# A change to a kernel

A Trainium2 kernel in raw Bass for eight cores. Each change is traced through the code before it is run; then its result is given, and at the end why.

## The inputs

From the reference program:

~~~python
kernel_name = 'mk_sandwich_d1_jaxref_4096_2bb5d5'
def setup_inputs(seed: int = 0):
    np.random.seed(seed)
    _w = jnp.asarray
    def _L0_attn_setup():
        import jax, jax.numpy as jnp
        import numpy as np
        B, S, HID = (1, 2048, 4096)
        H, HK, D = (32, 8, 128)
        L = D // 4
        key = jax.random.key(seed)
        ks = jax.random.split(key, 7)
        s = 0.02
        return {'hidden_states': jax.random.normal(ks[0], (B, S, HID), jnp.float32), 'Wq': jax.random.normal(ks[1], (H * D, HID), jnp.float32) * s, 'Wk_down': jax.random.normal(ks[2], (HK * L, HID), jnp.float32) * s, 'Wv_down': jax.random.normal(ks[3], (HK * L, HID), jnp.float32) * s, 'Wk_up': jax.random.normal(ks[4], (HK * D, HK * L), jnp.float32) * s, 'Wv_up': jax.random.normal(ks[5], (HK * D, HK * L), jnp.float32) * s, 'Wo': jax.random.normal(ks[6], (HID, H * D), jnp.float32) * s}
    _L0_attn_in = _L0_attn_setup()
    def _L0_ffn_setup():
        import jax, jax.numpy as jnp
        import numpy as np
        R = 16
        NUM_EXPERTS = 8
        TOP_K = 2
        LORA_ALPHA = 32
        SCALING = LORA_ALPHA / R
        key = jax.random.key(seed)
        ks = jax.random.split(key, 6)
        d_in, d_out = (4096, 4096)
        x = jax.random.normal(ks[0], (4, 2048, d_in), dtype=jnp.float32)
        W_base = jax.random.normal(ks[1], (d_out, d_in), dtype=jnp.float32) * 0.02
        b_base = jax.random.normal(ks[2], (d_out,), dtype=jnp.float32) * 0.02
        W_router = jax.random.normal(ks[3], (NUM_EXPERTS, d_in), dtype=jnp.float32) * 0.01
        A = jax.random.normal(ks[4], (NUM_EXPERTS, R, d_in), dtype=jnp.float32) * 0.02
        B = jax.random.normal(ks[5], (NUM_EXPERTS, d_out, R), dtype=jnp.float32) * 0.02
        return {'x': x, 'W_base': W_base, 'b_base': b_base, 'W_router': W_router, 'A': A, 'B': B}
    _L0_ffn_in = _L0_ffn_setup()
    _d = {
        "L0_attn_hidden_states": _L0_attn_in["hidden_states"],
        "L0_attn_Wq": _L0_attn_in["Wq"],
        "L0_attn_Wk_down": _L0_attn_in["Wk_down"],
        "L0_attn_Wv_down": _L0_attn_in["Wv_down"],
        "L0_attn_Wk_up": _L0_attn_in["Wk_up"],
        "L0_attn_Wv_up": _L0_attn_in["Wv_up"],
        "L0_attn_Wo": _L0_attn_in["Wo"],
        "L0_ffn_W_base": _L0_ffn_in["W_base"],
        "L0_ffn_b_base": _L0_ffn_in["b_base"],
        "L0_ffn_W_router": _L0_ffn_in["W_router"],
        "L0_ffn_A": _L0_ffn_in["A"],
        "L0_ffn_B": _L0_ffn_in["B"],
    }
    _x0 = _d["L0_attn_hidden_states"]
    _d["L0_attn_hidden_states"] = jax.random.normal(jax.random.fold_in(jax.random.key(seed), 1), (4, 2048, 4096), dtype=_x0.dtype)
    del _x0
    return _d
~~~

## The kernel

This version passes the check below. Parts that the changes do not touch are left out, as marked.

~~~python
import numpy as np
import ml_dtypes
import concourse.bass as bass
import concourse.mybir as mybir
from concourse.bass_utils import run_bass_kernel_spmd
from contextlib import ExitStack
F32 = mybir.dt.float32
BF16 = mybir.dt.bfloat16
I32 = mybir.dt.int32
AF = mybir.ActivationFunctionType
ALU = mybir.AluOpType
AX = mybir.AxisListType
AP = bass.AP
NPBF = ml_dtypes.bfloat16
D = 4096
S = 2048
HK, H, DH = 8, 32, 128
EPS = 1e-5
ISQ = float(1.0 / np.sqrt(128.0))
NSLOT = 12
class Sem:
    def __init__(self, handle):
        self.h, self.n = handle, 0
class Queue:
    def __init__(self, sem):
        self.sem, self.jobs, self.passed = sem, [], {}
    def _waits(self, tokens):
        need = {}
        for tok in tokens:
            if tok is not None and self.passed.get(tok[0], 0) < tok[1]:
                self.passed[tok[0]] = tok[1]
                need[tok[0]] = tok[1]
        return list(need.items())
    def do(self, fn, *after, tell=True):
        waits = self._waits(after)
        if tell:
            self.sem.n += 1
        self.jobs.append((waits, fn, (self.sem, 1) if tell else None))
        return (self.sem, self.sem.n) if tell else None
    def dma(self, fn, sem, *after):
        waits = self._waits(after)
        sem.n += 16
        self.jobs.append((waits, fn, (sem, 16)))
        return (sem, sem.n)
    def wait(self, *after):
        self.jobs.append((self._waits(after), None, None))
    def emit(self, eng):
        for waits, fn, sig in self.jobs:
# ... lines 49 to 54 left out
def head_units():
    units = []
    for half in range(2):
        for i in range(4 * half + 4):
            q0 = 512 * half + max(0, i - 4 * half) * 128
            n = 512 * (half + 1) - q0
            diag = i >= 4 * half
            if n > 256:
                units.append((half, [(i, 0, q0, n, 0, diag)]))
                units.append((half, [(i, 1, q0, n, 0, diag)]))
            else:
                units.append((half, [(i, 0, q0, n, 0, diag), (i, 1, q0, n, n, diag)]))
    return units
class Program:
    def __init__(self):
# ... lines 70 to 72 left out
        ext = lambda n, s, d=F32, k="ExternalInput": nc.dram_tensor(n, s, d, kind=k).ap()
# ... lines 74 to 86 left out
        self.x2_h = nc.dram_tensor("x2_spill", [1024, D], BF16, kind="Internal").ap()
        base = 16512
        X, K, W, M = base, base + 65536, base + 139776, base + 188928
        M2, C = M + 16384, M + 20480
        at = lambda n, cols, d, off: nc.alloc_sbuf_tensor_at(n, [128, cols], d, offset=off)
        self.XO = at("XO", 32768, BF16, X)
        self.AU = at("AU", 32768, BF16, X)
        self.FU = at("FU", 32768, BF16, X)
        self.XT = at("XT", 32768, BF16, K)
        self.WKU = at("WKU", 4096, BF16, K)
        self.SQ = at("SQ", 4096, BF16, K + 65536)
        self.KV = at("KV", 9 * 4096, BF16, K)
        self.AT = at("AT", 32768, BF16, K)
        self.X3T = at("X3T", 32768, BF16, K)
        self.WRA = at("WRA", 4352, BF16, K + 65536)
# ... lines 102 to 104 left out
        self.TMP = at("TMP", 2048, F32, M)
        self.QT = at("QT", 3072, BF16, M)
        self.QSQ = at("QSQ", 1024, BF16, M + 6144)
        self.RSTD = at("RSTD", 1024, F32, M + 8192)
        self.MEAN = at("MEAN", 512, F32, M + 12288)
        self.RSO = at("RSO", 512, F32, M + 14336)
        self.REC = at("REC", 1024, F32, M + 12288)
        self.STG = at("STG", 3072, F32, M)
        self.HWT = at("HWT", 1024, BF16, M + 12288)
        self.HWR = at("HWR", 512, BF16, M + 14336)
        self.SML = at("SML", 256, F32, M + 15360)
        self.MSQ = at("MSQ", 512, F32, M2)
        self.PRB = at("PRB", 2048, BF16, M2)
        self.BT = at("BT", 2048, BF16, M2)
        self.SQS = at("SQS", 1024, BF16, M2 + 2048)
        self.ID = at("ID", 128, BF16, C)
        self.MSK = at("MSK", 256, BF16, C + 256)
        self.ONE = at("ONE", 128, BF16, C + 768)
        self.BN = at("BN", 384, F32, C + 1024)
        self.ST = at("ST", 208, F32, C + 2560)
        self.PP = [self.stack.enter_context(nc.psum_tensor(f"ps{i}", [128, 1024], F32)) for i in range(4)]
        sem = lambda n: Sem(self.stack.enter_context(nc.semaphore(n)))
        self.PE, self.ACT, self.DVE, self.POOL, self.SP = (
            Queue(sem(n)) for n in ("s_pe", "s_act", "s_dve", "s_pool", "s_sp"))
# ... lines 129 to 138 left out
        self.landed = []
        self.free = {b: () for b in range(8)}
    def bk(self, b, off=0, n=512, rows=128):
        return self.PP[b // 2][0:rows, 512 * (b % 2) + off:512 * (b % 2) + off + n]
    def st(self, c, n=1):
        return self.ST[:, c:c + n]
    def next_unit(self, *after):
        n = self.unit
        if n >= 192:
            return
        self.unit += 1
        src = (self.wq_h, self.wo_h, self.wb_h)[n // 64][n % 64]
        slot = n % NSLOT
        self.landed.append(self.POOL.dma(
            lambda e: e.dma_start(out=self.RING[:, 2048 * slot:2048 * (slot + 1)], in_=src),
            self.ring_sem[slot], *after))
    def rsqrt_steps(self, v, y, t, *after):
        DVE = self.DVE
# ... lines 157 to 169 left out
    def consts(self):
        SP, DVE = self.SP, self.DVE
        SP.dma(lambda e: e.dma_start(out=self.ID[:], in_=self.id_h[:]), self.cst_sem)
        self.cst = SP.dma(lambda e: e.dma_start(out=self.MSK[:], in_=self.msk_h[:]), self.cst_sem)
        self.ones = DVE.do(lambda e: e.memset(self.ONE[:], 1.0))
        self.eps = DVE.do(lambda e: e.memset(self.st(0), EPS))
    def phase_a(self):
        PE, ACT, DVE, POOL = self.PE, self.ACT, self.DVE, self.POOL
        wkv_tok, x_tok, issued = [], {}, []
        def pace():
            return issued[-8] if len(issued) >= 8 else None
        def load_wkv(q):
            wkv_tok.append(POOL.dma(
                lambda e: e.dma_start(out=self.RING[:, 2048 * q:2048 * (q + 1)], in_=self.wkv_h[q]),
                self.ring_sem[q], pace()))
            issued.append(wkv_tok[-1])
        def x_place(s, q):
            t = self.XO if s < 2 else self.XT
            return t, 16384 * (s % 2) + 2048 * q
        def load_x(s, q):
            t, off = x_place(s, q)
            x_tok[s, q] = POOL.dma(lambda e: e.dma_start(out=t[:, off:off + 2048], in_=self.xt_h[8 * s + q]),
                                   self.x_sem[8 * s + q], pace())
            issued.append(x_tok[s, q])
# ... lines 194 to 196 left out
        sq_tok, sq_used, kv_tok = {}, {}, {}
        def square(s, q):
            t, off = x_place(s, q)
            n = 8 * s + q
            half = 2048 * (n % 2)
            sq_tok[n] = ACT.do(lambda e: e.activation(out=self.SQ[:, half:half + 2048], in_=t[:, off:off + 2048],
                                                      func=AF.Square), x_tok[s, q], sq_used.get(n - 2))
# ... lines 204 to 213 left out
        def sum_unit(s, q):
            t, off = x_place(s, q)
            b = 4 + 2 * (s % 2)
            for i in range(4):
                PE.do(lambda e, i=i: e.matmul(out=self.bk(b), lhsT=self.ONE[:], rhs=t[:, off + 512 * i:off + 512 * (i + 1)],
                                              start=(q == 0 and i == 0), stop=(q == 7 and i == 3)),
                      self.ones, *(self.free[b] if q == 0 else ()), tell=False)
# ... lines 221 to 242 left out
        self.centred = None
# ... lines 244 to 281 left out
        for s in range(4):
# ... lines 283 to 297 left out
            if s == 2:
                for k in range(2):
                    self.wku_tok = POOL.dma(lambda e, k=k: e.dma_start(out=self.WKU[:, 2048 * k:2048 * (k + 1)],
                                                                       in_=self.wku_h[k]), self.wku_sem, tok)
        self.lat = lat_done[-1]
    def q_mm(self, h, n, banks):
        ic, half = n // 2, n % 2
        u = 2 * h + ic // 16
        col = 2048 * (u % NSLOT) + 128 * (ic % 16)
        tok = self.PE.do(lambda e: e.matmul(out=self.bk(banks[half]), lhsT=self.RING[:, col:col + 128],
                                            rhs=self.XO[:, 16384 * half + 512 * ic:16384 * half + 512 * (ic + 1)],
                                            start=(ic == 0), stop=(ic == 31)),
                         self.landed[u], self.centred, *(self.free[banks[half]] if ic == 0 else ()), tell=(n % 32 == 31))
        if n % 32 == 31:
            self.q_tok[h] = tok
            if self.unit >= NSLOT:
                self.next_unit(tok)
            else:
                self.owed.append(tok)
    def q_evict(self, h, banks):
        sl = 1024 * (h % 3)
        for half in range(2):
            tok = self.DVE.do(lambda e, half=half: e.tensor_tensor(
                out=self.QT[:, sl + 512 * half:sl + 512 * (half + 1)], in0=self.bk(banks[half]),
                in1=self.RSTD[:, 512 * half:512 * (half + 1)], op=ALU.mult), self.q_tok[h], self.lat, self.rstd_own,
                self.q_used.get(h - 3))
            self.free[banks[half]] = (tok,)
        self.q_ev[h] = tok
    def squares(self, t, off, *after):
        for half in range(2):
            tok = self.ACT.do(lambda e, half=half: e.activation(
                out=self.QSQ[:, 512 * half:512 * (half + 1)], in_=t[:, off + 512 * half:off + 512 * (half + 1)],
                func=AF.Square), self.qsq_used, self.lat, *after)
        self.qsq = tok
    def norm_mm(self, pair):
        for half in range(2):
            tok = self.PE.do(lambda e, half=half: e.matmul(
                out=self.bk(2 * pair + half), lhsT=self.ONE[:], rhs=self.QSQ[:, 512 * half:512 * (half + 1)],
                start=True, stop=True), self.qsq, *self.free[2 * pair + half], tell=(half == 1))
        self.qsq_used = tok
        return tok
    def norm_max(self, pair, col, tok):
        tok = self.DVE.do(lambda e: e.reduce_max(out=self.st(col), in_=self.PP[pair][:], axis=AX.X), tok,
                          self.bound_tok.get("used"))
        self.free[2 * pair] = self.free[2 * pair + 1] = (tok,)
        return tok
    def bound(self, h, qcol, *after):
        g = h // 4
        b = 24 + h % 3
        a = self.DVE.do(lambda e: e.scalar_tensor_tensor(out=self.st(28), in0=self.st(8 + 2 * (g % 2)), scalar=self.st(9 + 2 * (g % 2)),
                                                         in1=self.st(qcol), op0=ALU.max, op1=ALU.mult), self.bound_tok.get("used"), *after)
        a2 = self.DVE.do(lambda e: e.tensor_scalar(out=self.ST[:, 29:30].bitcast(I32), in0=self.ST[:, 28:29].bitcast(I32), scalar1=0.5,
                                                   scalar2=float(0x1FBD1DF5), op0=ALU.mult, op1=ALU.add), a)
        self.bound_tok[h] = self.bound_tok["used"] = self.DVE.do(lambda e: e.tensor_scalar(
            out=self.st(b), in0=self.st(29), scalar1=-1.05 * ISQ, scalar2=None, op0=ALU.mult), a2, self.exp_tok.get(20 * (h - 3) + 19))
    def up(self):
        PE, ACT, DVE = self.PE, self.ACT, self.DVE
        banks = [0, 1, 6, 7]
        count = [0]
        def evict(dst, b, tok):
            q = (ACT, DVE)[count[0] % 2]
            if q is ACT:
                done = ACT.do(lambda e: e.activation(out=dst, in_=b, func=AF.Copy), tok)
            else:
                done = DVE.do(lambda e: e.tensor_copy(out=dst, in_=b), tok)
            return done
        def key_tile(g, pr):
            b = banks[count[0] % 4]
            for jj in range(2):
                tok = PE.do(lambda e, jj=jj: e.matmul(
                    out=self.bk(b), lhsT=self.WKU[:, 1024 * jj + 128 * g:1024 * jj + 128 * (g + 1)],
                    rhs=AP(self.LAT, 2048 * pr + 256 * jj, [[8192, 128], [1024, 2], [1, 256]]),
                    start=(jj == 0), stop=(jj == 1)), self.lat, self.wku_tok, *self.free[b], tell=(jj == 1))
            off = 4096 * (g + 1) + 512 * pr
            self.k_tok[g, pr] = evict(self.KV[:, off:off + 512], self.bk(b), tok)
            self.free[b] = (self.k_tok[g, pr],)
            count[0] += 1
        def value_tile(kc, vh):
            b = banks[count[0] % 4]
            i, ab = kc // 2, kc % 2
            for jj in range(2):
                col = 1024 * i + 256 * (2 + jj) + 128 * ab
                tok = PE.do(lambda e, jj=jj, col=col: e.matmul(
                    out=self.bk(b), lhsT=self.LAT[:, col:col + 128],
                    rhs=self.WKU[:, 2048 + 1024 * jj + 512 * vh:2048 + 1024 * jj + 512 * (vh + 1)],
                    start=(jj == 0), stop=(jj == 1)), self.lat, self.wku_tok, *self.free[b], tell=(jj == 1))
            self.v_tok[kc, vh] = evict(AP(self.KV, 4096 * (4 * vh + 1) + 2048 + 128 * kc, [[36864, 128], [4096, 4], [1, 128]]),
                                       AP(self.PP[b // 2], 512 * (b % 2), [[1024, 128], [128, 4], [1, 128]]), tok)
            self.free[b] = (self.v_tok[kc, vh],)
            count[0] += 1
            return tok
        for g in range(8):
            for pr in range(4):
                key_tile(g, pr)
        rounds = {1: ("q", 0), 5: ("q", 1), 9: ("k", 0), 13: ("k", 1)}
        for kc in range(16):
            if kc in rounds:
                kind, n = rounds[kc]
                if kind == "q":
                    self.squares(self.QT, 1024 * n, self.q_ev[n])
                else:
                    self.squares(self.KV, 4096 + 1024 * n, self.k_tok[0, 2 * n], self.k_tok[0, 2 * n + 1])
            if kc - 2 in rounds:
                kind, n = rounds[kc - 2]
                tok = self.norm_max(2, (16 + n) if kind == "q" else 8 + n, self.norm_mm(2))
            for vh in range(2):
                last = value_tile(kc, vh)
        self.bound(0, 16, tok)
        self.bound(1, 17, tok)
        for _ in range(4):
            self.next_unit(last)
        for t in self.owed:
            self.next_unit(t)
        self.owed = []
    def phase_b(self):
        PE, ACT, DVE = self.PE, self.ACT, self.DVE
        self.q_tok, self.q_ev, self.q_used, self.bound_tok, self.exp_tok = {}, {}, {}, {}, {}
        self.k_tok, self.v_tok, self.owed, self.qsq_used = {}, {}, [], None
        for h, banks in ((0, (4, 5)), (1, (2, 3))):
            for n in range(64):
                self.q_mm(h, n, banks)
            self.q_evict(h, banks)
        self.up()
        units = head_units()
        NU = len(units)
        s_tok, mask_tok, pv_tok = {}, {}, {}
        norm_tok = self.norm_tok = {}
        s_free = {0: self.free[0], 1: self.free[1]}
        def scores(J):
            h, u = divmod(J, NU)
            half, pieces = units[u]
            g = h // 4
            kts = list(self.k_tok.values()) + list(self.v_tok.values()) if J == 0 else ()
            for n, (i, ab, q0, cols, off, diag) in enumerate(pieces):
                tok = PE.do(lambda e, i=i, ab=ab, q0=q0, cols=cols, off=off: e.matmul(
                    out=self.bk(J % 2, off, cols),
                    lhsT=self.KV[:, 4096 * (g + 1) + 256 * i + 128 * ab:4096 * (g + 1) + 256 * i + 128 * ab + 128],
                    rhs=self.QT[:, 1024 * (h % 3) + q0:1024 * (h % 3) + q0 + cols], start=True, stop=True),
                    self.q_ev[h], *kts, *(s_free[J % 2] if J < 2 else (self.exp_tok[J - 2],)), tell=(n == len(pieces) - 1))
            s_tok[J] = tok
            if u == NU - 1:
                self.q_used[h] = tok
        def soft(J):
            h, u = divmod(J, NU)
            half, pieces = units[u]
            tot = sum(p[3] for p in pieces)
            pb = 512 * (J % 4)
            self.exp_tok[J] = ACT.do(lambda e: e.activation(
                out=self.PRB[:, pb:pb + tot], in_=self.bk(J % 2, 0, tot), func=AF.Exp, bias=self.st(24 + h % 3), scale=ISQ),
                s_tok[J], self.bound_tok[h], pv_tok.get(J - 4))
            mask_tok[J] = self.exp_tok[J]
            if pieces[0][5]:
                n, ab = pieces[0][3], pieces[0][1]
                if len(pieces) == 1:
                    mask_tok[J] = DVE.do(lambda e: e.tensor_tensor(
                        out=self.PRB[:, pb:pb + 128], in0=self.PRB[:, pb:pb + 128],
                        in1=self.MSK[:, 128 * ab:128 * (ab + 1)], op=ALU.mult), self.exp_tok[J], self.cst)
                else:
                    mask_tok[J] = DVE.do(lambda e: e.tensor_tensor(
                        out=AP(self.PRB, pb, [[2048, 128], [n, 2], [1, 128]]), in0=AP(self.PRB, pb, [[2048, 128], [n, 2], [1, 128]]),
                        in1=AP(self.MSK, 0, [[256, 128], [128, 2], [1, 128]]), op=ALU.mult), self.exp_tok[J], self.cst)
        def values(J):
            h, u = divmod(J, NU)
            half, pieces = units[u]
            g = h // 4
            pb = 512 * (J % 4)
            first, last = u in (0, 6), u in (5, NU - 1)
            for n, (i, ab, q0, cols, off, diag) in enumerate(pieces):
                PE.do(lambda e, i=i, ab=ab, q0=q0, cols=cols, off=off, n=n: e.matmul(
                    out=self.bk(2 + half, q0 - 512 * half, cols),
                    lhsT=self.KV[:, 4096 * (g + 1) + 2048 + 256 * i + 128 * ab:4096 * (g + 1) + 2048 + 256 * i + 128 * ab + 128],
                    rhs=self.PRB[:, pb + off:pb + off + cols], start=first, stop=(last and n == len(pieces) - 1)),
                    mask_tok[J], *(self.free[2 + half] if first else ()), tell=False)
            for n, (i, ab, q0, cols, off, diag) in enumerate(pieces):
                tok = PE.do(lambda e, q0=q0, cols=cols, off=off, n=n: e.matmul(
                    out=self.bk(6 + half, q0 - 512 * half, cols), lhsT=self.ONE[:],
                    rhs=self.PRB[:, pb + off:pb + off + cols], start=first, stop=(last and n == len(pieces) - 1)),
                    *(self.free[6 + half] if first else ()), tell=(n == len(pieces) - 1))
            pv_tok[J] = tok
            if last:
                later.extend(normalise(h, half, tok))
        later = []
        def normalise(h, half, tok):
            box = []
            def rec(k):
                box.append(DVE.do(lambda e: e.reciprocal(
                    out=self.REC[:, 512 * half + 128 * k:512 * half + 128 * (k + 1)], in_=self.bk(6 + half, 128 * k, 128)),
                    tok, norm_tok.get((h - 1, half))))
                if k == 3:
                    self.free[6 + half] = (box[-1],)
            def scale():
                norm_tok[h, half] = DVE.do(lambda e: e.tensor_tensor(
                    out=self.AT[:, 1024 * h + 512 * half:1024 * h + 512 * (half + 1)], in0=self.bk(2 + half),
                    in1=self.REC[:, 512 * half:512 * (half + 1)], op=ALU.mult), box[-1])
                self.free[2 + half] = (norm_tok[h, half],)
            return [lambda k=k: rec(k) for k in range(4)] + [scale]
        QB = (4, 5)
        for J in range(32 * NU + 2):
            h, u = divmod(J, NU)
            if h < 32:
                scores(J)
                soft(J)
                kround = h % 4 in (1, 2) and h < 28
                first_u = 5 if kround else 3
                if u == 0 and 1 <= h <= 30:
                    qn = self.norm_mm(2)
                if u == 1 and 1 <= h <= 30:
                    tok = self.norm_max(2, 16 + (h + 1) % 3, qn)
                    self.bound(h + 1, 16 + (h + 1) % 3, tok)
                if kround:
                    g, r = h // 4 + 1, h % 4 - 1
                    if u == 1:
                        self.squares(self.KV, 4096 * (g + 1) + 1024 * r)
                    if u == 3:
                        self.norm_max(2, 8 + 2 * (g % 2) + r, self.norm_mm(2))
                if h + 2 < 32:
                    span = 18 - first_u
                    if first_u <= u < 18:
                        for n in range(64 * (u - first_u) // span, 64 * (u - first_u + 1) // span):
                            self.q_mm(h + 2, n, QB)
                    if u == 18:
                        self.q_evict(h + 2, QB)
                    if u == 19:
                        self.squares(self.QT, 1024 * ((h + 2) % 3), self.q_ev[h + 2])
            if J >= 2:
                values(J - 2)
            if later:
                later.pop(0)()
        for f in later:
            f()
        self.pv_end, self.s_end = pv_tok[32 * NU - 1], s_tok[32 * NU - 1]
        self.free[0], self.free[1] = (self.exp_tok[32 * NU - 2],), (self.exp_tok[32 * NU - 1],)
    TB = [4, 5, 0, 1, 2, 6, 3, 7]
    def load_xq(self, k, *after):
        t, c = divmod(k, 4)
        sl = 1024 * (k % 3)
        self.xq_tok[k] = self.SP.dma(lambda e: e.dma_start(out=self.STG[:, sl:sl + 1024],
                                                           in_=self.xq_h[128 * t:128 * (t + 1), 1024 * c:1024 * (c + 1)]),
                                     self.xq_sem[k % 3], *after)
    def dense(self, t, u, og, A, n0, *after, tell=False, start, stop):
        b = self.TB[t]
        n = n0 + 8 * og + u
        off = 2048 * (n % NSLOT)
        def four(e):
            for c in range(4):
                a = 1024 * (4 * u + c) + 128 * t
                ins = e.matmul(out=self.bk(b), lhsT=A[:, a:a + 128], rhs=self.RING[:, off + 512 * c:off + 512 * (c + 1)],
                               start=(start and c == 0), stop=(stop and c == 3))
            return ins
        return self.PE.do(four, self.landed[n], *after, *(self.free[b] if start else ()), tell=tell)
    def phase_c(self):
        PE, ACT, DVE, SP, POOL = self.PE, self.ACT, self.DVE, self.SP, self.POOL
# ... lines 550 to 557 left out
        bn = {}
        def evict(t, og, tok):
            b = self.TB[t]
            off = 4096 * t + 512 * og
            ev = ACT.do(lambda e: e.activation(out=self.AU[:, off:off + 512], in_=self.bk(b), func=AF.Copy), tok)
            self.free[b] = (ev,)
            c = 48 * t + 6 * og
            bn[t, og] = DVE.do(lambda e: e.bn_stats(out=self.BN[:, c:c + 6], in_=self.AU[:, off:off + 512]), ev)
        for og in range(7):
            for u in range(8):
                for t in range(8):
                    tok = self.dense(t, u, og, self.AT, 64, *((self.norm_tok[4 * u + 3, 0], self.norm_tok[4 * u + 3, 1]) if og == 0 else ()),
                                     start=(u == 0), stop=(u == 7), tell=(u == 7 or t == 7))
                    if u == 7:
                        evict(t, og, tok)
                    if t == 7:
                        self.next_unit(tok)
        self.x3_ready, self.sqs_end = {}, None
        def stage1(t):
            mv, r, tmp, cc = 32 + 2 * t, 48 + t, 56 + t, 64 + t
            a = DVE.do(lambda e: e.bn_aggr(out=self.st(mv, 2), in_=self.BN[:, 48 * t:48 * (t + 1)]), bn[t, 7])
            a = self.rsqrt_steps(mv + 1, r, tmp, a)
            c = DVE.do(lambda e: e.scalar_tensor_tensor(out=self.st(cc), in0=self.st(mv), scalar=-1.0, in1=self.st(r),
                                                        op0=ALU.mult, op1=ALU.mult), a)
            sq = [self.sqs_end]
            for k in range(4):
                off, sl, n = 4096 * t + 1024 * k, 1024 * ((4 * t + k) % 3), 4 * t + k
                x = DVE.do(lambda e, off=off, sl=sl, n=n: e.scalar_tensor_tensor(
                    out=self.AU[:, off:off + 1024], in0=self.AU[:, off:off + 1024], scalar=self.st(r),
                    in1=self.STG[:, sl:sl + 1024], op0=ALU.mult, op1=ALU.add, accum_out=self.st(80 + n)), a, self.xq_tok[n])
                if n + 3 < 32:
                    self.load_xq(n + 3, x)
                sq.append(ACT.do(lambda e, off=off, n=n: e.activation(
                    out=self.SQS[:], in_=self.AU[:, off:off + 1024], func=AF.Square, accum_out=self.st(112 + n)), x, self.pv_end, sq[-1]))
            self.sqs_end = sq[-1]
            sp = SP.dma(lambda e: e.dma_start(out=self.x2_h[128 * t:128 * (t + 1), :], in_=self.AU[:, 4096 * t:4096 * (t + 1)]),
                        self.sp_sem[t % 2], x)
            return x, sq[-1], sp
        def stage2(t, x, sq, sp):
            m, v, r, tmp = 144 + t, 152 + t, 160 + t, 168 + t
            a = DVE.do(lambda e: e.reduce_sum(out=self.st(m), in_=self.st(80 + 4 * t, 4), axis=AX.X), x)
# ... lines 599 to 620 left out
        stage2(7, *prev)
    def load_bt(self, og, *after):
        b = 1024 * (og % 2)
        sem = self.bt_sem[og % 2]
        self.POOL.dma(lambda e: e.dma_start(out=self.BT[:, b:b + 512], in_=self.bt_h[:, 512 * og:512 * (og + 1)]), sem, *after)
        self.bt_tok[og] = self.POOL.dma(lambda e: e.dma_start(out=self.BT[:, b + 512:b + 1024],
                                                              in_=AP(self.bb_h.tensor, 512 * og, [[0, 128], [1, 512]])), sem, *after)
    def phase_d(self):
        PE, ACT, DVE, SP, POOL = self.PE, self.ACT, self.DVE, self.SP, self.POOL
# ... lines 630 to 632 left out
        def router(t, b):
            def mms(e):
                for ic in range(32):
                    ins = e.matmul(out=self.bk(b, 0, 136), lhsT=self.X3T[:, 1024 * ic + 128 * t:1024 * ic + 128 * (t + 1)],
                                   rhs=self.WRA[:, 136 * ic:136 * (ic + 1)], start=(ic == 0), stop=(ic == 31))
                return ins
            tok = PE.do(mms, self.x3_ready[t], self.wra_tok, *self.free[b])
            self.router_end = tok
            L = 32 * t
# ... lines 642 to 659 left out
        def hw_turn(t, b):
# ... lines 661 to 665 left out
            self.free[b] = (hwt[t],)
        def lora(t, og):
            bt = 1024 * (og % 2)
            return PE.do(lambda e: e.matmul(out=self.bk(self.TB[t]), lhsT=self.HWT[:, 128 * t:128 * (t + 1)],
                                            rhs=self.BT[:, bt:bt + 512], start=False, stop=True), hwt[t], self.bt_tok[og])
        def evict(t, og, tok):
            b = self.TB[t]
            off, bt, c = 4096 * t + 512 * og, 1024 * (og % 2) + 512, 48 * t + 6 * og
            ev = DVE.do(lambda e: e.tensor_tensor(out=self.FU[:, off:off + 512], in0=self.bk(b), in1=self.BT[:, bt:bt + 512],
                                                  op=ALU.add), tok, self.bt_tok[og])
            self.free[b] = (ev,)
            bn[t, og] = DVE.do(lambda e: e.bn_stats(out=self.BN[:, c:c + 6], in_=self.FU[:, off:off + 512]), ev)
            loraed[og] = ev
        def tiles(og, ts, release, hook=None):
            for u in range(8):
                for t in ts:
# ... lines 682 to 697 left out
        def load_x2(t, hf):
            self.x2_tok[t, hf] = SP.dma(lambda e: e.dma_start(
                out=self.X2R[:, 2048 * hf:2048 * (hf + 1)], in_=self.x2_h[128 * t:128 * (t + 1), 2048 * hf:2048 * (hf + 1)]),
                self.x2_sem[hf], self.router_end, add_tok.get((t - 1, 2 * hf + 1)))
# ... lines 702 to 704 left out
        for og in range(1, 7):
# ... lines 706 to 748 left out
def own_tokens(p):
    return np.concatenate([np.arange(128) + 128 * (2 * i + p) for i in range(8)])
# ... lines 751 to 753 left out
    get = lambda n: np.asarray(inputs[n], f32)
# ... lines 755 to 773 left out
def make_mask(p):
    c = np.arange(128)
    q = 128 * p + np.arange(128)
    out = []
    for par in (p, 1 - p):
        row = 32 * (c // 16) + 16 * par + c % 16
        out.append((row[:, None] <= q[None, :]).astype(NPBF))
    return np.concatenate(out, axis=1)
# ... lines 782 to 785 left out
    for core in range(8):
# ... lines 787 to 801 left out
    for core in range(8):
# ... lines 803 to 806 left out
~~~

## The check

Each version is built for the chip and then run in the instruction-level simulator with its race detector on. The run must end, and the outputs must be finite and agree with the reference within bounds. A version can fail by a data race, a semaphore race, a deadlock, NaN or inf, wrong values, a read of memory that it has not written, or a refusal by the build. The simulator fills memory that was never written with NaN and refuses most reads of bytes that still belong to an earlier tile. The race detector takes semaphore waits and drains, with what follows from them, as order. Queue order serves between TensorE's matmuls and transposes, except in the row-tile case below; on another engine it does not order a compute instruction's write after an earlier compute instruction's read, whatever the distance. It also counts as data races, when nothing orders them, two engines on one PSUM bank and 32-partition quadrant, reads included; two matmuls from different row tiles of one tiling mode into one bank and quadrant; and two Pool instructions in which different Q7 cores both read or both write the same 16 partitions, the cores being counted from each operand's start partition. A wait on an engine's compute instruction covers its earlier compute instructions. Most reads of SBUF or PSUM bytes last written under another tensor's name are refused, padding included.

## Change 1, to the kernel above

~~~diff
--- before.py
+++ after.py
@@ -18,6 +18,7 @@
 EPS = 1e-5
 ISQ = float(1.0 / np.sqrt(128.0))
 NSLOT = 12
+KV0, KVS, KVC = 4096, 4112, 37120
 class Sem:
     def __init__(self, handle):
         self.h, self.n = handle, 0
@@ -95,7 +96,7 @@
         self.XT = at("XT", 32768, BF16, K)
         self.WKU = at("WKU", 4096, BF16, K)
         self.SQ = at("SQ", 4096, BF16, K + 65536)
-        self.KV = at("KV", 9 * 4096, BF16, K)
+        self.KV = at("KV", KVC, BF16, K)
         self.AT = at("AT", 32768, BF16, K)
         self.X3T = at("X3T", 32768, BF16, K)
         self.WRA = at("WRA", 4352, BF16, K + 65536)
@@ -108,7 +109,7 @@
         self.RSTD = at("RSTD", 1024, F32, M + 8192)
         self.MEAN = at("MEAN", 512, F32, M + 12288)
         self.RSO = at("RSO", 512, F32, M + 14336)
-        self.REC = at("REC", 1024, F32, M + 12288)
+        self.ON = at("ON", 1024, BF16, M + 12288)
         self.STG = at("STG", 3072, F32, M)
         self.HWT = at("HWT", 1024, BF16, M + 12288)
         self.HWR = at("HWR", 512, BF16, M + 14336)
@@ -301,59 +302,66 @@
                                                                        in_=self.wku_h[k]), self.wku_sem, tok)
         self.lat = lat_done[-1]
     def q_mm(self, h, n, banks):
-        ic, half = n // 2, n % 2
+        half, ic = n // 32, n % 32
         u = 2 * h + ic // 16
         col = 2048 * (u % NSLOT) + 128 * (ic % 16)
         tok = self.PE.do(lambda e: e.matmul(out=self.bk(banks[half]), lhsT=self.RING[:, col:col + 128],
                                             rhs=self.XO[:, 16384 * half + 512 * ic:16384 * half + 512 * (ic + 1)],
                                             start=(ic == 0), stop=(ic == 31)),
-                         self.landed[u], self.centred, *(self.free[banks[half]] if ic == 0 else ()), tell=(n % 32 == 31))
-        if n % 32 == 31:
-            self.q_tok[h] = tok
+                         self.landed[u], self.centred, *(self.free[banks[half]] if ic == 0 else ()),
+                         tell=(ic == 31 or n == 47))
+        if n in (47, 63):
             if self.unit >= NSLOT:
                 self.next_unit(tok)
             else:
                 self.owed.append(tok)
-    def q_evict(self, h, banks):
-        sl = 1024 * (h % 3)
-        for half in range(2):
-            tok = self.DVE.do(lambda e, half=half: e.tensor_tensor(
-                out=self.QT[:, sl + 512 * half:sl + 512 * (half + 1)], in0=self.bk(banks[half]),
-                in1=self.RSTD[:, 512 * half:512 * (half + 1)], op=ALU.mult), self.q_tok[h], self.lat, self.rstd_own,
-                self.q_used.get(h - 3))
-            self.free[banks[half]] = (tok,)
-        self.q_ev[h] = tok
-    def squares(self, t, off, *after):
-        for half in range(2):
-            tok = self.ACT.do(lambda e, half=half: e.activation(
-                out=self.QSQ[:, 512 * half:512 * (half + 1)], in_=t[:, off + 512 * half:off + 512 * (half + 1)],
-                func=AF.Square), self.qsq_used, self.lat, *after)
-        self.qsq = tok
-    def norm_mm(self, pair):
-        for half in range(2):
-            tok = self.PE.do(lambda e, half=half: e.matmul(
-                out=self.bk(2 * pair + half), lhsT=self.ONE[:], rhs=self.QSQ[:, 512 * half:512 * (half + 1)],
-                start=True, stop=True), self.qsq, *self.free[2 * pair + half], tell=(half == 1))
-        self.qsq_used = tok
-        return tok
-    def norm_max(self, pair, col, tok):
-        tok = self.DVE.do(lambda e: e.reduce_max(out=self.st(col), in_=self.PP[pair][:], axis=AX.X), tok,
-                          self.bound_tok.get("used"))
-        self.free[2 * pair] = self.free[2 * pair + 1] = (tok,)
-        return tok
-    def bound(self, h, qcol, *after):
-        g = h // 4
-        b = 24 + h % 3
-        a = self.DVE.do(lambda e: e.scalar_tensor_tensor(out=self.st(28), in0=self.st(8 + 2 * (g % 2)), scalar=self.st(9 + 2 * (g % 2)),
-                                                         in1=self.st(qcol), op0=ALU.max, op1=ALU.mult), self.bound_tok.get("used"), *after)
-        a2 = self.DVE.do(lambda e: e.tensor_scalar(out=self.ST[:, 29:30].bitcast(I32), in0=self.ST[:, 28:29].bitcast(I32), scalar1=0.5,
-                                                   scalar2=float(0x1FBD1DF5), op0=ALU.mult, op1=ALU.add), a)
-        self.bound_tok[h] = self.bound_tok["used"] = self.DVE.do(lambda e: e.tensor_scalar(
-            out=self.st(b), in0=self.st(29), scalar1=-1.05 * ISQ, scalar2=None, op0=ALU.mult), a2, self.exp_tok.get(20 * (h - 3) + 19))
+        if ic == 31:
+            sl = 1024 * (h % 3) + 512 * half
+            ev = self.DVE.do(lambda e: e.tensor_tensor(
+                out=self.QT[:, sl:sl + 512], in0=self.bk(banks[half]), in1=self.RSTD[:, 512 * half:512 * (half + 1)],
+                op=ALU.mult), tok, self.lat, self.rstd_own, self.q_used.get(h - 3))
+            self.free[banks[half]] = (ev,)
+            self.q_ev[h, half] = ev
+    def square(self, src, *after):
+        sl = self.qsq_n % 2
+        self.qsq_n += 1
+        tok = self.ACT.do(lambda e: e.activation(out=self.QSQ[:, 512 * sl:512 * (sl + 1)], in_=src, func=AF.Square),
+                          self.qsq_used[sl], self.lat, *after)
+        return sl, tok
+    def norm(self, sq, b, col):
+        sl, sq_tok = sq
+        tok = self.PE.do(lambda e: e.matmul(out=self.bk(b), lhsT=self.ONE[:], rhs=self.QSQ[:, 512 * sl:512 * (sl + 1)],
+                                            start=True, stop=True), sq_tok, *self.free[b])
+        self.qsq_used[sl] = tok
+        got = self.DVE.do(lambda e: e.reduce_max(out=self.st(col), in_=self.bk(b), axis=AX.X), tok, self.bound_done)
+        self.free[b] = (got,)
+        return got
+    def key_max(self, g, tok):
+        c = 8 + 4 * (g % 2)
+        self.kmax = self.DVE.do(lambda e: e.reduce_max(out=self.st(20 + g % 2), in_=self.st(c, 4), axis=AX.X), tok)
+    def bound(self, h, tok):
+        q, b = 200 + 2 * (h % 3), 24 + h % 3
+        a = self.DVE.do(lambda e: e.scalar_tensor_tensor(out=self.st(28), in0=self.st(q), scalar=self.st(q + 1),
+                                                         in1=self.st(20 + (h // 4) % 2), op0=ALU.max, op1=ALU.mult),
+                        tok, self.kmax, self.bound_done)
+        a = self.DVE.do(lambda e: e.tensor_scalar(out=self.ST[:, 29:30].bitcast(I32), in0=self.ST[:, 28:29].bitcast(I32),
+                                                  scalar1=0.5, scalar2=float(0x1FBD1DF5), op0=ALU.mult, op1=ALU.add), a)
+        self.bound_tok[h] = self.bound_done = self.DVE.do(lambda e: e.tensor_scalar(
+            out=self.st(b), in0=self.st(29), scalar1=-1.05 * ISQ, scalar2=None, op0=ALU.mult), a,
+            self.exp_tok.get(20 * (h - 3) + 19))
+    def q_src(self, h, half):
+        off = 1024 * (h % 3) + 512 * half
+        return self.QT[:, off:off + 512]
+    def k_src(self, g, r):
+        off = KV0 + KVS * g + 512 * r
+        return self.KV[:, off:off + 512]
     def up(self):
         PE, ACT, DVE = self.PE, self.ACT, self.DVE
         banks = [0, 1, 6, 7]
         count = [0]
+        for g in range(8):
+            self.v_ones = self.POOL.do(lambda e, g=g: e.memset(
+                AP(self.KV, KV0 + KVS * g + 2048 + 128, [[KVC, 128], [129, 16], [1, 1]]), 1.0), self.lat)
         def evict(dst, b, tok):
             q = (ACT, DVE)[count[0] % 2]
             if q is ACT:
@@ -368,8 +376,7 @@
                     out=self.bk(b), lhsT=self.WKU[:, 1024 * jj + 128 * g:1024 * jj + 128 * (g + 1)],
                     rhs=AP(self.LAT, 2048 * pr + 256 * jj, [[8192, 128], [1024, 2], [1, 256]]),
                     start=(jj == 0), stop=(jj == 1)), self.lat, self.wku_tok, *self.free[b], tell=(jj == 1))
-            off = 4096 * (g + 1) + 512 * pr
-            self.k_tok[g, pr] = evict(self.KV[:, off:off + 512], self.bk(b), tok)
+            self.k_tok[g, pr] = evict(self.k_src(g, pr), self.bk(b), tok)
             self.free[b] = (self.k_tok[g, pr],)
             count[0] += 1
         def value_tile(kc, vh):
@@ -381,7 +388,7 @@
                     out=self.bk(b), lhsT=self.LAT[:, col:col + 128],
                     rhs=self.WKU[:, 2048 + 1024 * jj + 512 * vh:2048 + 1024 * jj + 512 * (vh + 1)],
                     start=(jj == 0), stop=(jj == 1)), self.lat, self.wku_tok, *self.free[b], tell=(jj == 1))
-            self.v_tok[kc, vh] = evict(AP(self.KV, 4096 * (4 * vh + 1) + 2048 + 128 * kc, [[36864, 128], [4096, 4], [1, 128]]),
+            self.v_tok[kc, vh] = evict(AP(self.KV, KV0 + KVS * 4 * vh + 2048 + 129 * kc, [[KVC, 128], [KVS, 4], [1, 128]]),
                                        AP(self.PP[b // 2], 512 * (b % 2), [[1024, 128], [128, 4], [1, 128]]), tok)
             self.free[b] = (self.v_tok[kc, vh],)
             count[0] += 1
@@ -389,51 +396,53 @@
         for g in range(8):
             for pr in range(4):
                 key_tile(g, pr)
-        rounds = {1: ("q", 0), 5: ("q", 1), 9: ("k", 0), 13: ("k", 1)}
+        rounds = [("q", 0, 0), ("q", 0, 1), ("q", 1, 0), ("q", 1, 1), ("k", 0, 0), ("k", 0, 1), ("k", 0, 2), ("k", 0, 3)]
+        pend = {}
         for kc in range(16):
-            if kc in rounds:
-                kind, n = rounds[kc]
-                if kind == "q":
-                    self.squares(self.QT, 1024 * n, self.q_ev[n])
-                else:
-                    self.squares(self.KV, 4096 + 1024 * n, self.k_tok[0, 2 * n], self.k_tok[0, 2 * n + 1])
-            if kc - 2 in rounds:
-                kind, n = rounds[kc - 2]
-                tok = self.norm_max(2, (16 + n) if kind == "q" else 8 + n, self.norm_mm(2))
+            if 1 <= kc <= 8:
+                kind, n, r = rounds[kc - 1]
+                pend[kc + 2] = (kind, n, r, self.square(self.q_src(n, r), self.q_ev[n, r]) if kind == "q"
+                                else self.square(self.k_src(n, r), self.k_tok[n, r]))
+            if kc in pend:
+                kind, n, r, sq = pend[kc]
+                tok = self.norm(sq, 4 + kc % 2, 200 + 2 * n + r if kind == "q" else 8 + r)
             for vh in range(2):
-                last = value_tile(kc, vh)
-        self.bound(0, 16, tok)
-        self.bound(1, 17, tok)
+                end = value_tile(kc, vh)
+        self.key_max(0, tok)
+        self.bound(0, self.kmax)
+        self.bound(1, self.kmax)
         for _ in range(4):
-            self.next_unit(last)
+            self.next_unit(end)
         for t in self.owed:
             self.next_unit(t)
         self.owed = []
+    PVB = (2, 2, 2, 3, 3, 3, 6, 6)
+    PVO = (0, 129, 258, 0, 129, 258, 0, 129)
     def phase_b(self):
         PE, ACT, DVE = self.PE, self.ACT, self.DVE
-        self.q_tok, self.q_ev, self.q_used, self.bound_tok, self.exp_tok = {}, {}, {}, {}, {}
-        self.k_tok, self.v_tok, self.owed, self.qsq_used = {}, {}, [], None
+        self.q_ev, self.q_used, self.bound_tok, self.exp_tok = {}, {}, {}, {}
+        self.k_tok, self.v_tok, self.owed = {}, {}, []
+        self.qsq_n, self.qsq_used, self.bound_done = 0, [None, None], None
         for h, banks in ((0, (4, 5)), (1, (2, 3))):
             for n in range(64):
                 self.q_mm(h, n, banks)
-            self.q_evict(h, banks)
         self.up()
         units = head_units()
         NU = len(units)
-        s_tok, mask_tok, pv_tok = {}, {}, {}
-        norm_tok = self.norm_tok = {}
+        s_tok, mask_tok, pv_tok, on_tok, turned = {}, {}, {}, {}, {}
+        at_tok = self.at_tok = {}
         s_free = {0: self.free[0], 1: self.free[1]}
         def scores(J):
             h, u = divmod(J, NU)
             half, pieces = units[u]
             g = h // 4
-            kts = list(self.k_tok.values()) + list(self.v_tok.values()) if J == 0 else ()
+            kts = list(self.k_tok.values()) + list(self.v_tok.values()) + [self.v_ones] if J == 0 else ()
             for n, (i, ab, q0, cols, off, diag) in enumerate(pieces):
-                tok = PE.do(lambda e, i=i, ab=ab, q0=q0, cols=cols, off=off: e.matmul(
-                    out=self.bk(J % 2, off, cols),
-                    lhsT=self.KV[:, 4096 * (g + 1) + 256 * i + 128 * ab:4096 * (g + 1) + 256 * i + 128 * ab + 128],
+                kt = KV0 + KVS * g + 256 * i + 128 * ab
+                tok = PE.do(lambda e, kt=kt, q0=q0, cols=cols, off=off: e.matmul(
+                    out=self.bk(J % 2, off, cols), lhsT=self.KV[:, kt:kt + 128],
                     rhs=self.QT[:, 1024 * (h % 3) + q0:1024 * (h % 3) + q0 + cols], start=True, stop=True),
-                    self.q_ev[h], *kts, *(s_free[J % 2] if J < 2 else (self.exp_tok[J - 2],)), tell=(n == len(pieces) - 1))
+                    self.q_ev[h, half], *kts, *(s_free[J % 2] if J < 2 else (self.exp_tok[J - 2],)), tell=(n == len(pieces) - 1))
             s_tok[J] = tok
             if u == NU - 1:
                 self.q_used[h] = tok
@@ -461,73 +470,85 @@
             half, pieces = units[u]
             g = h // 4
             pb = 512 * (J % 4)
-            first, last = u in (0, 6), u in (5, NU - 1)
-            for n, (i, ab, q0, cols, off, diag) in enumerate(pieces):
-                PE.do(lambda e, i=i, ab=ab, q0=q0, cols=cols, off=off, n=n: e.matmul(
-                    out=self.bk(2 + half, q0 - 512 * half, cols),
-                    lhsT=self.KV[:, 4096 * (g + 1) + 2048 + 256 * i + 128 * ab:4096 * (g + 1) + 2048 + 256 * i + 128 * ab + 128],
-                    rhs=self.PRB[:, pb + off:pb + off + cols], start=first, stop=(last and n == len(pieces) - 1)),
-                    mask_tok[J], *(self.free[2 + half] if first else ()), tell=False)
-            for n, (i, ab, q0, cols, off, diag) in enumerate(pieces):
-                tok = PE.do(lambda e, q0=q0, cols=cols, off=off, n=n: e.matmul(
-                    out=self.bk(6 + half, q0 - 512 * half, cols), lhsT=self.ONE[:],
-                    rhs=self.PRB[:, pb + off:pb + off + cols], start=first, stop=(last and n == len(pieces) - 1)),
-                    *(self.free[6 + half] if first else ()), tell=(n == len(pieces) - 1))
+            blocks = [(i, ab, q0 // 128 + k, off + 128 * k) for (i, ab, q0, cols, off, diag) in pieces for k in range(cols // 128)]
+            for n, (i, ab, blk, off) in enumerate(blocks):
+                b = self.PVB[blk]
+                first = (u == 0 and blk in (0, 3)) or (u == 6 and blk == 6)
+                vt = KV0 + KVS * g + 2048 + 129 * (2 * i + ab)
+                tok = PE.do(lambda e, b=b, blk=blk, vt=vt, off=off, first=first, end=(i == blk and ab == 1): e.matmul(
+                    out=self.bk(b, self.PVO[blk], 129), lhsT=self.PRB[:, pb + off:pb + off + 128],
+                    rhs=self.KV[:, vt:vt + 129], start=first, stop=end, skip_group_check=True),
+                    mask_tok[J], *(self.free[b] if first else ()), tell=(n == len(blocks) - 1))
             pv_tok[J] = tok
-            if last:
-                later.extend(normalise(h, half, tok))
-        later = []
-        def normalise(h, half, tok):
-            box = []
-            def rec(k):
-                box.append(DVE.do(lambda e: e.reciprocal(
-                    out=self.REC[:, 512 * half + 128 * k:512 * half + 128 * (k + 1)], in_=self.bk(6 + half, 128 * k, 128)),
-                    tok, norm_tok.get((h - 1, half))))
-                if k == 3:
-                    self.free[6 + half] = (box[-1],)
-            def scale():
-                norm_tok[h, half] = DVE.do(lambda e: e.tensor_tensor(
-                    out=self.AT[:, 1024 * h + 512 * half:1024 * h + 512 * (half + 1)], in0=self.bk(2 + half),
-                    in1=self.REC[:, 512 * half:512 * (half + 1)], op=ALU.mult), box[-1])
-                self.free[2 + half] = (norm_tok[h, half],)
-            return [lambda k=k: rec(k) for k in range(4)] + [scale]
-        QB = (4, 5)
+        def normalise(h, n, tok):
+            b, b0, nb = ((2, 0, 3), (3, 3, 3), (6, 6, 2))[n]
+            ps, po = self.PP[b // 2], 512 * (b % 2)
+            r = DVE.do(lambda e: e.reciprocal(out=self.st(180 + b0, nb), in_=AP(ps, po + 128, [[1024, 128], [129, nb]])),
+                       tok, on_tok.get((h - 1, n)))
+            on_tok[h, n] = DVE.do(lambda e: e.tensor_tensor(
+                out=AP(self.ON, 128 * b0, [[1024, 128], [128, nb], [1, 128]]),
+                in0=AP(ps, po, [[1024, 128], [129, nb], [1, 128]]),
+                in1=AP(self.ST, 180 + b0, [[208, 128], [1, nb], [0, 128]]), op=ALU.mult), r, turned.get((h - 1, n)))
+            self.free[b] = (on_tok[h, n],)
+        def turn(h, n):
+            b0, nb = ((0, 3), (3, 3), (6, 2))[n]
+            for k in range(nb):
+                c = 128 * (b0 + k)
+                tok = PE.do(lambda e, k=k, c=c: e.matmul(out=self.bk(7, 128 * k, 128), lhsT=self.ON[:, c:c + 128], rhs=self.ID[:],
+                                                         start=True, stop=True),
+                            on_tok[h, n], self.cst, *self.free[7], tell=(k == nb - 1))
+            turned[h, n] = tok
+            c = 1024 * h + 128 * b0
+            at_tok[h, n] = DVE.do(lambda e: e.tensor_copy(out=self.AT[:, c:c + 128 * nb], in_=self.bk(7, 0, 128 * nb)), tok)
+            self.free[7] = (at_tok[h, n],)
+        self.turn = turn
+        sq = {}
         for J in range(32 * NU + 2):
             h, u = divmod(J, NU)
             if h < 32:
                 scores(J)
                 soft(J)
-                kround = h % 4 in (1, 2) and h < 28
-                first_u = 5 if kround else 3
-                if u == 0 and 1 <= h <= 30:
-                    qn = self.norm_mm(2)
+            if u == 0 and h >= 1:
+                normalise(h - 1, 1, pv_tok[J - 3])
+            if h < 32:
                 if u == 1 and 1 <= h <= 30:
-                    tok = self.norm_max(2, 16 + (h + 1) % 3, qn)
-                    self.bound(h + 1, 16 + (h + 1) % 3, tok)
-                if kround:
-                    g, r = h // 4 + 1, h % 4 - 1
-                    if u == 1:
-                        self.squares(self.KV, 4096 * (g + 1) + 1024 * r)
-                    if u == 3:
-                        self.norm_max(2, 8 + 2 * (g % 2) + r, self.norm_mm(2))
+                    sq["q1"] = self.square(self.q_src(h + 1, 1), self.q_ev[h + 1, 1])
+                if u == 2 and h >= 1:
+                    normalise(h - 1, 2, pv_tok[J - 3])
+                    turn(h - 1, 1)
+                if u == 4 and h >= 1:
+                    turn(h - 1, 2)
+                if u == 6 and 1 <= h <= 30:
+                    self.bound(h + 1, self.norm(sq["q1"], 7, 200 + 2 * ((h + 1) % 3) + 1))
+                if u == 8:
+                    normalise(h, 0, pv_tok[J - 3])
+                if u == 10:
+                    turn(h, 0)
+                if u == 11 and h <= 29:
+                    sq["q0"] = self.square(self.q_src(h + 2, 0), self.q_ev[h + 2, 0])
+                if u == 13 and h <= 29:
+                    self.norm(sq["q0"], 7, 200 + 2 * ((h + 2) % 3))
+                if h < 28 and h % 4 in (1, 2):
+                    g, r = h // 4 + 1, 2 * (h % 4 - 1)
+                    if u == 6:
+                        sq["k0"] = self.square(self.k_src(g, r))
+                    if u == 8:
+                        self.norm(sq["k0"], 7, 8 + 4 * (g % 2) + r)
+                    if u == 14:
+                        sq["k1"] = self.square(self.k_src(g, r + 1))
+                    if u == 16:
+                        tok = self.norm(sq["k1"], 7, 8 + 4 * (g % 2) + r + 1)
+                        if h % 4 == 2:
+                            self.key_max(g, tok)
                 if h + 2 < 32:
-                    span = 18 - first_u
-                    if first_u <= u < 18:
-                        for n in range(64 * (u - first_u) // span, 64 * (u - first_u + 1) // span):
-                            self.q_mm(h + 2, n, QB)
-                    if u == 18:
-                        self.q_evict(h + 2, QB)
-                    if u == 19:
-                        self.squares(self.QT, 1024 * ((h + 2) % 3), self.q_ev[h + 2])
+                    for n in range(64 * u // NU, 64 * (u + 1) // NU):
+                        self.q_mm(h + 2, n, (4, 5))
             if J >= 2:
                 values(J - 2)
-            if later:
-                later.pop(0)()
-        for f in later:
-            f()
+        normalise(31, 2, pv_tok[32 * NU - 1])
         self.pv_end, self.s_end = pv_tok[32 * NU - 1], s_tok[32 * NU - 1]
         self.free[0], self.free[1] = (self.exp_tok[32 * NU - 2],), (self.exp_tok[32 * NU - 1],)
-    TB = [4, 5, 0, 1, 2, 6, 3, 7]
+    TB = [4, 5, 0, 1, 2, 3, 6, 7]
     def load_xq(self, k, *after):
         t, c = divmod(k, 4)
         sl = 1024 * (k % 3)
@@ -566,12 +587,14 @@
         for og in range(7):
             for u in range(8):
                 for t in range(8):
-                    tok = self.dense(t, u, og, self.AT, 64, *((self.norm_tok[4 * u + 3, 0], self.norm_tok[4 * u + 3, 1]) if og == 0 else ()),
+                    tok = self.dense(t, u, og, self.AT, 64, *(self.at_tok[4 * u + 3, n] for n in range(3) if og == 0),
                                      start=(u == 0), stop=(u == 7), tell=(u == 7 or t == 7))
                     if u == 7:
                         evict(t, og, tok)
                     if t == 7:
                         self.next_unit(tok)
+                    if og == 0 and u == 0 and t in (3, 4):
+                        self.turn(31, t - 2)
         self.x3_ready, self.sqs_end = {}, None
         def stage1(t):
             mv, r, tmp, cc = 32 + 2 * t, 48 + t, 56 + t, 64 + t
~~~

### Trace

1. Hunks in order.
 - Constants `KV0, KVS, KVC = 4096, 4112, 37120`; `KV` grows to 37120 columns.
 - `REC` is replaced by `ON`, bf16, at M+12288.
 - `q_mm` runs half-major and evicts inside; `q_evict` is gone.
 - `squares`/`norm_mm`/`norm_max` become `square`/`norm`: half-width, two QSQ slots picked by `qsq_n % 2`, one PSUM bank. `key_max` is added; `bound` takes ST columns 200..205 and 20/21.
 - `up`: Pool memsets of a ones column in V, V stride 129, `rounds` now eight, banks 4/5.
 - `values`: P is the stationary operand, V plus ones moves, 129 columns, banks 2, 3, 6.
 - `normalise`, `turn` (bank 7) and a new schedule.
 - `TB` is reordered; phase C waits on `at_tok` and calls `turn(31, 1)` and `turn(31, 2)`.

2. Space. `KV` is 37120·2 = 74240 bytes, and W − K = 139776 − 65536 = 74240, so it fits exactly. Group 7 ends at 4096 + 8·4112 = 36992. `ON` takes 2048 bytes, M+12288..M+14336, below M2 = M+16384. ST reaches 205 of 208. All fits.

3. Does AT overwrite live KV? Heads 4g..4g+3 write columns 4096g..4096g+4095, and group g starts at 4096 + 4112g. For g = 0 that is 0..4095 against 4096; for g = 7, 28672..32767 against 32880. Earlier groups were last read by values matmuls queued on PE before the `turn` whose token the AT copy waits on. Closed.

4. `q_mm` order. n = 0..31 is half 0, n = 32..63 half 1. Unit 2h is last read at n = 47 (half 1, ic 15), unit 2h+1 at n = 63. `tell=(ic == 31 or n == 47)` gives tokens at 31, 47 and 63, and the ring slot is released with `if n in (47, 63)`. The eviction waits on `tok` from ic 31. Closed.

5. Ones column. `AP(self.KV, KV0 + KVS * g + 2048 + 128, [[KVC, 128], [129, 16], [1, 1]])` hits offset 128 of each of 16 V blocks; `value_tile` writes offsets 0..127. `scores(0)` waits for `self.v_ones`, the last memset, which covers the earlier ones. The memsets wait for `self.lat`; which phase A readers that token covers is partly in left-out lines, so nothing is concluded there.

6. PSUM groups in `values`. Units: u 0–5 are half 0, u 6–19 half 1. At u = 0, block 0 starts bank 2 and block 3 starts bank 3; at u = 6, block 6 starts bank 6. Blocks 1, 2, 4, 5, 7 never start. The Trainium skill's PSUM page says a first-flag matmul clears the bits of the whole 2 KiB bank on the quadrants it writes, and later matmuls overwrite where the bit is clear. Columns 0..128, 129..257, 258..386 are disjoint, and the output spans all 128 partitions. In bank 3, block 4 first writes at u = 6, after the u = 0 clear, with no second clear. Values are right.

7. `normalise` timing. `normalise(h, 0)` at u = 8 uses `pv_tok[J - 3]`, u = 5; bank 2's last write is u = 4. `normalise(h-1, 1)` at u = 0 uses u = 17 of the former head; block 5 ends there, and u 18/19 write bank 6 only. `normalise(h-1, 2)` at u = 2 uses u = 19. Each next start waits on `self.free[b]`, set to `on_tok`. ON reuse waits on `turned`, ST 180..187 reuse on `on_tok`. Closed.

8. Bank 7 is shared by `turn` and in-loop `norm`; both take `*self.free[7]` and then replace it with their DVE reader. In phase C, `turn(31, 1)` follows t = 3 and `turn(31, 2)` follows t = 4, before t = 7 starts bank 7. u = 7 asks for `at_tok[31, n]`, which exists by then. Closed.

9. Maxima. `norm` waits on `bound_done` before rewriting ST columns; `key_max` waits on a `norm` result that waited likewise. Group g+1's `key_max` comes at h%4 = 2, u = 16, before `bound` for its first head at the next head's u = 6. Closed.

10. QSQ slots in `up`. Can a third `square` overtake the first `norm`? The write waits on `self.qsq_used[sl]`, and that list is set only inside `norm`: `self.qsq_used[sl] = tok`. In the loop, `if 1 <= kc <= 8:` queues the square first; `if kc in pend:` queues the norm after it, two trips late (`pend[kc + 2]`). By hand, from `qsq_used = [None, None]`:
 - kc 1: square #0, slot 0, due at kc 3.
 - kc 2: square #1, slot 1, due at kc 4.
 - kc 3: square #2, slot 0, reads `qsq_used[0]`, still None. Only afterwards is norm #0 queued, reading slot 0.
 - kc 4: square #3, slot 1, `qsq_used[1]` still None; then norm #1.
 - kc 5: square #4, slot 0, waits for norm #0, while norm #2 is queued later.
 - kc 8: square #7, slot 1, waits for norm #3; norm #5, reading slot 1, comes later.
 Three squares are live over two slots.

11. Does another wait order norm #0's PE read against square #2's ACT write? Square #2 also waits on `self.lat` and `self.q_ev[1, 0]`, both earlier. ACT jobs before it include `evict` copies, which wait on PE key and value tiles queued before norm #0. Norm #0 waits on square #0's token and `self.free[4]`, a DVE eviction; PE jobs before it wait on bank evictions queued before square #2. So neither direction is ordered: ACT may write QSQ[0:512] before, during or after PE reads it. The architecture page of the Trainium skill states that engines run in parallel and synchronize only through semaphores. The fault stands, and it recurs for squares #3 to #7.

12. In the main loop the same slots are safe: q1 runs from u = 1 to 6, with its norm queued before square k0 at u = 6; k0 ends at 8, q0 runs 11 to 13, k1 14 to 16. At most one is pending, so each square finds the last norm of its slot recorded.

13. Weighing. The QSQ conflict in `up` is missing from the wait lists on every schedule, so the race detector should report it between ACT and PE. Wrong maxima could follow (head 0's bound from head 1's squares), but they rank behind the race. No deadlock or build fault was found in the printed lines. The forecast is a data race on QSQ.

Verdict before the run: it fails with a data race (chance of passing: 4 in 100).

### Result

The version failed with a data race.

~~~text
RaceCondition: Single-core race (core 0)
WRITE(QSQ_58) without proper synchronization with prior op READ(QSQ_58) which is PE instruction #1101, but this WRITE is only synchronized with PE instructions through #1098.
Prior Instruction I-1308 :  PE Matmult out=[dt.float32@ps2_set+512:[[1024, 128], [1, 512]]] in=[dt.bfloat16@QSQ_58_set:[[1024, 128], [1, 512]], dt.bfloat16@ONE_73_set:[[128, 128], [1, 128]]] start_tensor_calc=True stop_tensor_calc=True tile_size=(128, 128) tile_position=(0, 0)  update:S[s_pe]++1
Current Instruction I-12830 : ACT Activation out=[dt.bfloat16@QSQ_58_set:[[1024, 128], [1, 512]]] in=[dt.bfloat16@QT_57_set+1024:[[3072, 128], [1, 512]], 0, 1, 0] func=ActivationFunctionType.Square  update:S[s_act]++1
~~~

## Trying a fix

Step 10 found this fault. PE #1101 is norm #0 at `kc` 3, reading QSQ slot 0 into bank 5 (`ps2` +512); the ACT write is square #2, from QT +1024, ordered only through #1098. The repair must queue each trip's `norm` before its `square`.

~~~diff
--- before.py
+++ after.py
@@ -400,11 +400,11 @@
         pend = {}
         for kc in range(16):
+            if kc in pend:
+                kind, n, r, sq = pend[kc]
+                tok = self.norm(sq, 4 + kc % 2, 200 + 2 * n + r if kind == "q" else 8 + r)
             if 1 <= kc <= 8:
                 kind, n, r = rounds[kc - 1]
                 pend[kc + 2] = (kind, n, r, self.square(self.q_src(n, r), self.q_ev[n, r]) if kind == "q"
                                 else self.square(self.k_src(n, r), self.k_tok[n, r]))
-            if kc in pend:
-                kind, n, r, sq = pend[kc]
-                tok = self.norm(sq, 4 + kc % 2, 200 + 2 * n + r if kind == "q" else 8 + r)
             for vh in range(2):
                 end = value_tile(kc, vh)
~~~

At `kc` 3 `norm` #0 records its token in `qsq_used[0]` before square #2 reads it; the same holds for every later pair, so two squares at most are live. ACT then waits for PE work that needs only earlier work (ACT squares, evictions, the `reduce_max` of earlier norms and the like), so no cycle arises. The remaining risk is a fault that this race hid, chiefly where the left-out lines of phases C and D meet the new `TB` order. A pass is likely. Chance of passing: 80 in 100.

The patched version passed the check.

The run confirms that this one move clears the reported race and that no other fault stops the check; the patched version was not run on a chip. It is a real cure: each later square in `up` waits for the norm that last read its slot. It gives up only the unsafe overlap, and keeps the change. The word "must" before the run was too strong: by the code, `pend[kc + 1]` in place of `pend[kc + 2]` would also queue each norm before its slot is reused, but that was not run. The main loop already queues each norm before the square that reuses its slot.

## Why change 1 failed

The rule comes from the code and the message: overwriting a slot must be ordered after its last read on another engine, by a wait or by what follows from one, and a token stored after the wait list is built cannot supply that order. Before the change each norm was queued two trips after its squares and the rounds lay four trips apart, so `self.qsq_used` was set in time. On a chip head 1's squares could reach head 0's maximum; the size of the output error was not measured.

The trace in hindsight. The forecast was right; steps 10 and 11 decided it. Step 11 is false in "`self.free[4]`": at kc 3 the bank is 4 + 3 % 2 = 5, so norm #0 waits on `self.free[5]`; the conclusion stands. Step 5 left the memset order after `self.lat` open because of left-out lines, and the passing run settles that for the checker. The recurrence for squares #3 to #7 follows from the code; the message shows only #2. The patched version has no such fault.

To carry over. When a buffer's slots rotate and the release token is stored by the consumer's call, check in queue order that the consumer of a slot is queued before the producer that reuses it; count the producers queued ahead of it against the slots.
